# A change to a kernel

A Trainium2 kernel in raw Bass. Each change is traced through the code before it is run; then its result is given, and at the end why.

## The inputs

The reference program's inputs, by name, type and shape:

~~~text
L0_attn_a_x: float32 [8, 256, 128]
L0_attn_a_Mq: float32 [128, 512]
L0_attn_a_Mk: float32 [128, 512]
L0_attn_a_Mv: float32 [128, 128]
L0_attn_b_wq: float32 [128, 128]
L0_attn_b_w_down: float32 [128, 64]
L0_attn_b_wk_up: float32 [64, 128]
L0_attn_b_wv_up: float32 [64, 128]
L0_attn_b_wo: float32 [128, 128]
L0_ffn_w_gate: float32 [128, 8]
L0_ffn_b_gate: float32 [8]
L0_ffn_W1: float32 [8, 128, 512]
L0_ffn_b1: float32 [8, 512]
L0_ffn_W2: float32 [8, 512, 128]
L0_ffn_b2: float32 [8, 128]
~~~

## The kernel

This version passes the check below. Parts that the changes do not touch are left out, as marked.

~~~python
from contextlib import ExitStack
import numpy as np
import concourse.bass as bass
from concourse import mybir
ALU = mybir.AluOpType
ACT = mybir.ActivationFunctionType
AX = mybir.AxisListType
F32 = mybir.dt.float32
BF16 = mybir.dt.bfloat16
I32 = mybir.dt.int32
U32 = mybir.dt.uint32
P = 128
D = 128
B = 8
T = 256
NT = B * T // P
EPS = 1e-5
HA = 8
KA = 64
VA = D // HA
RT = T // HA
SCALE_A = 1.0 / 8.0
# ... lines 23 to 28 stand in the diff
HB = 16
DB = D // HB
LAT = 64
PAGE = 32
NPG = T // PAGE
SCALE_B = float(1.0 / np.sqrt(np.float32(DB)))
MASKED = -1e30
class Chain:
    def __init__(self, eng, sem):
        self.eng, self.sem, self.base, self.k = eng, sem, 0, 0
    def inc(self, ins):
        ins.then_inc(self.sem, 1)
        self.k += 1
    def wait(self):
        self.eng.wait_ge(self.sem, self.base + self.k)
# ... lines 44 to 48 left out
def build(nc, x_in, Mq_in, Mk_in, Mv_in, wq_in, wdown_in, wkup_in, wvup_in, wo_in,
          wg_in, bg_in, W1_in, b1_in, W2_in, b2_in, cst_in, sel_in, out, xs_dram):
    with ExitStack() as ctx:
        def sb(name, shape, dt=F32):
            return ctx.enter_context(nc.sbuf_tensor(name, shape, dt))
        def sem(name):
            return ctx.enter_context(nc.semaphore(name))
        x = sb("x", [P, NT, D])
        xnb = sb("xnb", [P, 2, 2, D])
        xnT = sb("xnT", [D, NT + 2, P])
# ... lines 59 to 63 left out
        ident = const("ident")
        stat = sb("stat", [P, 2, 2, 6])
        mv = sb("mv", [P, 2, 2, 2])
        rstd = sb("rstd", [P, 2, 2])
        consts = sb("consts", [P, 2, 2])
        Mq = sb("Mq", [D, HA * KA])
        Mk = sb("Mk", [D, HA * KA])
        Mv = sb("Mv", [D, HA * VA])
        xb = sb("xb", [D, 2, T])
        QT = sb("QT", [P, 2, HA, P])
        KT = sb("KT", [P, 2, 2, 4, HA, RT])
        Va = sb("Va", [P, 2, 2, HA * VA])
        E = sb("E", [P, 4, 2, 2, T])
        nmax = sb("nmax", [P, 4, 4])
        den = sb("den", [P, 4, 4])
# ... lines 79 to 87 stand in the diff
        zeros = sb("zeros", [P, D])
        lg = sb("lg", [P, 2, NE])
        lmax = sb("lmax", [P, 2])
        lsub = sb("lsub", [P, NT, NE])
        lexp = sb("lexp", [P, NT, NE])
        route_p = sb("route_p", [P, 2, NT])
        cand = sb("cand", [P, 2, NE])
        cmax = sb("cmax", [P, 2])
        onehot = sb("onehot", [P, 2, NE])
        pair = sb("pair", [P, NE])
        sofar = sb("sofar", [P, NE])
# ... lines 99 to 101 left out
        mine = sb("mine", [P, 2, NE])
        pos_f = sb("pos_f", [P, 2])
        pos = sb("pos", [P, NT], U32)
        posb = sb("posb", [P, 2, 2], U32)
        past = sb("past", [P, SLOTS, NE])
        expert_f = sb("expert_f", [P, SLOTS])
        expert = sb("expert", [P, SLOTS], I32)
        skip = sb("skip", [P, NE])
        skipped = sb("skipped", [P, SLOTS, NE])
        row_f = sb("row_f", [P, SLOTS])
# ... lines 112 to 118 stand in the diff
        sel = sb("sel", [P, HB, P], BF16)
        identb = sb("identb", [P, P], BF16)
        wq = sb("wq", [D, HB * DB])
        wdown = sb("wdown", [D, LAT])
        wkv = sb("wkv", [LAT, 2 * D])
        wo = sb("wo", [D, D])
        latT = sb("latT", [LAT, T])
        turn = sb("turn", [P, 2, 2, 2, D])
        rest = sb("rest", [P, 2, 2, D])
        rest2 = sb("rest2", [P, 2, 2, D])
# ... lines 129 to 143 left out
        kT = KT[:, :, :, :, :, :].rearrange("p a h s j i -> p (a h s j i)").bitcast(BF16).rearrange(
            "p (a n h t) -> p a n h t", a=2, h=2, t=T)
        Eb = E[:, :, :, :, :].rearrange("p s h c q -> p (s h c q)")[:, 0:2 * 3 * 512].rearrange(
            "p (a k c) -> p a k c", a=2, c=512)
        pb = [ctx.enter_context(nc.psum_tensor(f"bank{i}", [P, 512], F32)) for i in range(4)]
        S4 = ctx.enter_context(nc.psum_tensor("S4", [P, 4, 512], F32))
        S = [S4[:, 0:2, :], S4[:, 2:4, :]]
        loaded = sem("loaded")
        x_loaded = [sem(f"x_loaded{g}") for g in range(4)]
        stored = sem("stored")
# ... lines 154 to 160 stand in the diff
        a_evd = sem("a_evd")
        a_eva = sem("a_eva")
        a_scores = sem("a_scores")
        a_max = sem("a_max")
        a_exp = sem("a_exp")
        a_rden = sem("a_rden")
        a_vs = sem("a_vs")
        a_av = sem("a_av")
        a_ot = sem("a_ot")
        a_f = sem("a_f")
        a_x = sem("a_x")
# ... lines 172 to 180 stand in the diff
              ("const", "chain0", "zero", "xb", "p1", "latT", "turnq", "p2", "turnk", "v", "vb", "chain", "split", "rep", "tq", "qT", "tk",
               "kT", "kTa", "s", "max", "mchain", "ms", "mt", "mT", "st", "exp", "pv", "ot", "on", "rsum", "att",
               "at", "attT", "y", "x")}
        b_loaded = sem("b_loaded")
        sel_loaded = sem("sel_loaded")
        w_loaded = sem("w_loaded")
# ... lines 187 to 192 stand in the diff
            for u in range(2):
                mask = const(name)[:, 16 * u:16 * u + 16].unsqueeze(1).unsqueeze(1).to_broadcast([P, 2, HB, 16])
                copies.append((t[:, :, u, :, 48:64], mask))
        copies.append((identb[:, :], ident))
        def own(n, c):
            return n == 3 or (n == 1 and isinstance(c, int) and c >= B - 2)
        def normed(n, c, p):
            if own(n, c):
                return yg[:, 2 * c:2 * c + 2, :]
            return xnb[:, p, :, :]
        def waits(eng, s, value):
            if not isinstance(value, int) or value > 0:
                eng.wait_ge(s, value)
        def live(tile):
            return not isinstance(tile, int) or 0 <= tile < SLOTS
        def there(b):
            return not isinstance(b, int) or 0 <= b < B
        def b_rounds(eng, round_):
            for b in (-1, 0):
                round_(b, b % 2)
            with eng.Fori(0, 2) as h:
# ... lines 214 to 220 left out
        def b_parts(eng, chain, p, k):
# ... lines 222 to 226 left out
            if k == 0:
                flat = [turn[:, j, :, :, :].rearrange("p i u c -> p (i u c)") for j in range(2)]
                chain.inc(eng.tensor_tensor(rest[:, :, :, :].rearrange("p i u c -> p (i u c)"), flat[0], flat[1], ALU.add))
            for i in range(2):
                if k == 0:
                    chain.inc(eng.tensor_tensor(part(i, 0), view(turn[:, 0, :, :, :], i), view(turn[:, 1, :, :, :], i),
                                                ALU.add))
                elif k == 1:
                    chain.inc(eng.tensor_tensor(part(i, 1), view(rest, i), part(i, 0), ALU.subtract))
                    chain.inc(eng.tensor_tensor(view(rest2, i), view(rest, i), part(i, 0), ALU.subtract))
# ... lines 237 to 254 stand in the diff
        def _(sp):
            for g in range(4):
                sp.dma_start(x[:, 4 * g:4 * g + 4, :], x_view[:, 4 * g:4 * g + 4, :]).then_inc(x_loaded[g], 16)
            sp.dma_start(cst[:, :], cst_in).then_inc(loaded, 16)
            sp.dma_start(Mq[:, :], Mq_in).then_inc(loaded, 16)
            sp.dma_start(Mk[:, :], Mk_in).then_inc(loaded, 16)
            sp.dma_start(Mv[:, :], Mv_in).then_inc(loaded, 16)
            sp.dma_start(yg[:, :, :], sel_in.rearrange("p (h k) -> p h k", h=HB)).then_inc(sel_loaded, 16)
            sp.dma_start(wq[:, :], wq_in).then_inc(b_loaded, 16)
            sp.dma_start(wdown[:, :], wdown_in).then_inc(b_loaded, 16)
            sp.dma_start(wkv[:, 0:D], wkup_in).then_inc(b_loaded, 16)
            sp.dma_start(wkv[:, D:2 * D], wvup_in).then_inc(b_loaded, 16)
# ... lines 267 to 294 stand in the diff
                sp.wait_ge(ffn[1]["x"], 2 * c + 2)
                sp.dma_start(out_view[:, 2 * c:2 * c + 2, :], x[:, 2 * c:2 * c + 2, :]).then_inc(stored, 16)
            sp.wait_ge(stored, 16 * B)
        def evacuate_a(eng, p, i, bank):
            copy = eng.tensor_copy if eng.engine == mybir.EngineType.DVE else eng.copy
            j0 = 4 * bank
            if i == 0:
                src = pb[bank][:, :].rearrange("p (j t) -> p j t", j=4)
                if eng.engine == mybir.EngineType.DVE:
                    return eng.tensor_scalar(QT[:, p, j0:j0 + 4, :], src, SCALE_A, None, ALU.mult)
                return eng.mul(QT[:, p, j0:j0 + 4, :], src, SCALE_A)
# ... lines 306 to 309 left out
                        dst = KT[64 * h:64 * h + 64, p, h, :, j0 + jj:j0 + 4:2, :].rearrange("p s m i -> p m s i")
                        last = copy(dst, src[:, :, h, :].rearrange("p m (s i) -> p m s i", s=4))
                return last
            src = pb[bank][:, 0:HA * 32].rearrange("p (j c d) -> p j c d", j=HA, c=2)
            last = copy(Va[:, p, :, :].rearrange("p c (j d) -> p j c d", d=VA), src)
            return last
        @block.vector
        def _(dve):
            def norm_stats(n, c, p):
                s = norm[n]
# ... lines 320 to 326 stand in the diff
            def norm_apply(n, c, p):
                s = norm[n]
                dve.wait_ge(s["rstd"], c + 1)
                if own(n, c):
                    if n == 1:
                        dve.wait_ge(copied, len(copies))
                elif isinstance(c, int) and c < 2:
                    if n > 0:
                        dve.wait_ge(norm[n - 1]["xt"], B)
                        if n == 2:
                            dve.wait_ge(ffn[0][f"scat{p}"], 16 * (NT // 2 - 2))
                else:
                    dve.wait_ge(s["xt"], c - 1)
                    if n % 2:
                        dve.wait_ge(ffn[n // 2][f"scat{p}"], (c - p) * 16)
                for u in range(2):
                    last = dve.tensor_scalar(normed(n, c, p)[:, u, :], x[:, bass.ds(c * 2 + u, 1), :].squeeze(1),
                                             mv[:, p, u, 0:1], rstd[:, p, u:u + 1], ALU.subtract, ALU.mult)
                last.then_inc(s["xn"], 1)
            def route_logits(n, c, p, bank):
                f = ffn[n]
                chain = Chain(dve, f["chain1"])
                chain.restart(c * 7)
                dve.wait_ge(f["logits"], c + 1)
                chain.link(dve.tensor_tensor(lg[:, :, :], bank[:, 0:2 * NE].rearrange("p (t e) -> p t e", e=NE),
                                             bg[:, :].unsqueeze(1).to_broadcast([P, 2, NE]), ALU.add))
                chain.link(dve.tensor_reduce(lmax[:, :], lg[:, :, :], AX.X, ALU.max))
                lmb = lmax[:, :].unsqueeze(2).to_broadcast([P, 2, NE])
                chain.inc(dve.tensor_tensor(lsub[:, bass.ds(c * 2, 2), :], lg[:, :, :], lmb, ALU.subtract))
                chain.link(dve.tensor_tensor(cand[:, :, :], lg[:, :, :], lmb, ALU.is_equal))
                chain.link(dve.tensor_tensor(cand[:, :, :], cand[:, :, :],
                                             const("order").unsqueeze(1).to_broadcast([P, 2, NE]), ALU.mult))
                chain.link(dve.tensor_reduce(cmax[:, :], cand[:, :, :], AX.X, ALU.max))
                chain.link(dve.tensor_tensor(onehot[:, :, :], cand[:, :, :],
                                             cmax[:, :].unsqueeze(2).to_broadcast([P, 2, NE]), ALU.is_equal))
                assert chain.k == 7
                dve.tensor_tensor(pair[:, :], onehot[:, 0, :], onehot[:, 1, :], ALU.add).then_inc(f["counts"], 1)
            def route_places(n, c, p, bank):
                f = ffn[n]
                chain = Chain(dve, f["chain2"])
                chain.restart(c * 5)
                dve.wait_ge(f["rank"], c + 1)
                chain.link(dve.tensor_tensor(place[:, 0, :], bank[:, 2 * NE:3 * NE], const("region"), ALU.add))
                chain.link(dve.tensor_tensor(place[:, 1, :], place[:, 0, :], onehot[:, 0, :], ALU.add))
                chain.link(dve.tensor_tensor(mine[:, :, :], place[:, :, :], onehot[:, :, :], ALU.mult))
                chain.link(dve.tensor_reduce(pos_f[:, :], mine[:, :, :], AX.X, ALU.add))
                last = dve.tensor_copy(pos[:, bass.ds(c * 2, 2)], pos_f[:, :])
                if not own(2 * n + 1, c):
                    last = dve.tensor_copy(posb[:, p, :], pos_f[:, :])
                last.then_inc(f["pos"], 1)
                chain.link(dve.tensor_tensor(sofar[:, :], sofar[:, :], pair[:, :], ALU.add))
# ... lines 378 to 399 left out
            def a_step(b, hp, p, lag, nxt):
                g = b * 4 + hp
                dve.wait_ge(a_scores, g + 1)
                dve.tensor_reduce(nmax[:, hp, :], S4[:, 2 * (hp % 2):2 * (hp % 2) + 2, :]
# ... lines 404 to 432 left out
                dve.tensor_copy(OT[:, :, :, q, :], pb[2][:, 0:128].rearrange("p (h j i) -> p h j i", h=2, j=2)
                                ).then_inc(a_ot, 1)
            def a_add(b, bank=pb[3]):
                dve.wait_ge(a_f, b + 1)
                xs = x[:, bass.ds(b * 2, 2), :]
                dve.tensor_tensor(xs, xs, bank[:, 0:256].rearrange("p (h c) -> p h c", h=2), ALU.add
                                  ).then_inc(a_x, 1)
            dve.wait_ge(a_zero, 2)
            for i in range(3):
                a_evacuate(0, 0, i)
# ... lines 443 to 449 stand in the diff
                for hp in range(4):
                    a_step(h * 2 + 4, hp, 0, True, True)
            for hp in range(4):
                a_step(7, hp, 1, True, False)
            a_recip(31, 3)
            norm_apply(1, 6, 0)
            a_outT(30, 2)
            route_logits(0, 5, 1, pb[3])
            a_outT(31, 3)
            route_places(0, 5, 1, pb[3])
# ... lines 460 to 467 left out
            def ffn_table(n):
# ... lines 469 to 471 left out
                dve.wait_ge(f["totals"], 1)
                link(dve.tensor_tensor(above[:, :, :], pb[3][:, 3 * NE:4 * NE].unsqueeze(2).to_broadcast([P, NE, NT]),
                                       const("steps").unsqueeze(1).to_broadcast([P, NE, NT]), ALU.is_gt))
                link(dve.tensor_reduce(tiles[:, 0, :], above[:, :, :], AX.X, ALU.add))
                link(dve.tensor_tensor_scan(tiles[:, 1, :], const("ones")[:, 0:NE], tiles[:, 0, :], 0.0,
                                            ALU.mult, ALU.add))
                chain.inc(dve.tensor_tensor(past[:, :, :],
                                            const("slots").unsqueeze(2).to_broadcast([P, SLOTS, NE]),
                                            tiles[:, 1, :].unsqueeze(1).to_broadcast([P, SLOTS, NE]), ALU.is_ge))
                link(dve.tensor_scalar(skip[:, :], tiles[:, 0, :], -float(P), float(REGION), ALU.mult, ALU.add))
                chain.inc(dve.tensor_reduce(expert_f[:, :], past[:, :, :], AX.X, ALU.add))
                link(dve.tensor_tensor(skipped[:, :, 0:NE - 1], past[:, :, 0:NE - 1],
                                       skip[:, 0:NE - 1].unsqueeze(1).to_broadcast([P, SLOTS, NE - 1]), ALU.mult))
                chain.inc(dve.tensor_scalar(expert[:, :], expert_f[:, :], float(NE - 1), None, ALU.min))
                link(dve.tensor_reduce(row_f[:, :], skipped[:, :, 0:NE - 1], AX.X, ALU.add))
                dve.scalar_tensor_tensor(out=row[:, :], in0=const("slots"), scalar=float(P), in1=row_f[:, :],
                                         op0=ALU.mult, op1=ALU.add).then_inc(f["table"], 1)
            def ffn_weights(n):
                f = ffn[n]
                chain = Chain(dve, f["chain"])
                chain.restart(9)
                dve.wait_ge(f["exp"], 2)
                chain.link(dve.tensor_reduce(route_p[:, 1, :], lexp[:, :, :], AX.X, ALU.add))
                chain.link(dve.reciprocal(route_p[:, 0, :], route_p[:, 1, :]))
# ... lines 496 to 502 stand in the diff
                        dve.wait_ge(f["xt"], s + 2)
                        waits(dve, f["h"], s)
# ... lines 505 to 523 stand in the diff
                for t in (2 * c, 2 * c + 1):
                    dve.scalar_tensor_tensor(out=x[:, t, :], in0=yg[:, t, :], scalar=route_p[:, 0, t:t + 1],
                                             in1=x[:, t, :], op0=ALU.mult, op1=ALU.add).then_inc(f["x"], 1)
            dve.wait_ge(ffn[0]["chain1"], 7 * B)
            dve.sem_inc(ffn[0]["exp"], 1)
            ffn_table(0)
            ffn_weights(0)
            ffn_tiles(0)
            def b_turn(b, i, src, done):
                dve.wait_ge(bs["latT"] if i == 0 else bs["v"], b + 1)
                cos = const("cos").rearrange("p (u d) -> p u d", u=2)
                sin = const("sin").rearrange("p (u r) -> p u r", u=2)
                for u in range(2):
                    v = src(u).rearrange("p (h d) -> p h d", d=DB)
                    o = [turn[:, k, i, u, :].rearrange("p (h d) -> p h d", d=DB) for k in range(2)]
                    c = cos[:, u, :].unsqueeze(1).to_broadcast([P, HB, DB])
                    sn = sin[:, u, 0:DB].unsqueeze(1).to_broadcast([P, HB, DB])
# ... lines 541 to 548 left out
            def b_repeat(b, p):
                dve.wait_ge(bs["split"], b + 1)
                waits(dve, bs["tk"], b * 2 - 2)
                for t, hi, mid in ((qs, (0, 1), (2, 3)), (ks, (0, 2), (1, 3))):
                    v = t[:, p, :, :, :].rearrange("p u h c -> p (u h) c")
                    dst = v[:, :, 8 * hi[1]:8 * hi[1] + 32].rearrange("p n (m d) -> p n m d", d=8)[:, :, 0:4:3, :]
                    dve.tensor_copy(dst, v[:, :, 0:8].unsqueeze(2).to_broadcast([P, 2 * HB, 2, 8]))
                    last = dve.tensor_copy(v[:, :, 8 * mid[1]:8 * mid[1] + 8], v[:, :, 8 * mid[0]:8 * mid[0] + 8])
                last.then_inc(bs["rep"], 1)
            def b_max(b, q):
                if q == 0:
                    waits(dve, bs["ms"], b)
# ... lines 561 to 566 left out
                dve.tensor_reduce(nm[:, 0, 4 * q:4 * q + 4], S4[:, 3, :].rearrange("p (h k) -> p h k", h=4),
                                  AX.X, ALU.max, negate=True).then_inc(bs["max"], 1)
            def b_normal(b, u):
# ... lines 570 to 573 left out
                waits(dve, bs["at"], b)
                dve.tensor_tensor(att[:, u, :].rearrange("p (h d) -> p h d", d=DB), o[:, :, 0:DB],
                                  rsum[:, u, :].unsqueeze(2).to_broadcast([P, HB, DB]), ALU.mult
# ... lines 577 to 585 left out
            def b_round(b, p):
# ... lines 587 to 621 left out
                if l:
                    dve.wait_ge(bs["at"], b)
# ... lines 624 to 630 left out
                if l:
                    dve.wait_ge(bs["y"], b)
                    xs = x[:, bass.ds((b - 1) * 2, 2), :]
                    dve.tensor_tensor(xs, xs, pb[1][:, 0:T].rearrange("p (u c) -> p u c", u=2), ALU.add
# ... lines 635 to 661 left out
            dve.sem_inc(bs["split"], 1)
# ... lines 663 to 668 left out
            dve.wait_ge(ffn[1]["chain1"], 7 * B)
            dve.sem_inc(ffn[1]["exp"], 1)
# ... lines 671 to 676 left out
        def _(act):
            def norm_out(n, c, p, bank):
                s = norm[n]
                act.wait_ge(s["xt"], c + 1)
# ... lines 681 to 684 left out
                else:
                    dst = xnT[:, 2 * c:2 * c + 2, :]
                act.copy(dst, bank[:, 0:T].rearrange("p (t c) -> p t c", t=2)).then_inc(s["xnT"], 1)
# ... lines 688 to 692 left out
            def a_step(b, hp, p, lag, nxt):
# ... lines 694 to 698 left out
                for h in range(2):
                    for c in range(2):
                        k = 2 * h + c
                        last = act.activation(E[:, hp, h, c, :], S[hp % 2][:, h, c * T:(c + 1) * T], ACT.Exp,
                                              bias=nmax[:, hp, k:k + 1], accum_out=den[:, hp, k:k + 1])
# ... lines 704 to 721 left out
            with act.Fori(0, 2) as h:
                for hp in range(4):
                    a_step(h * 2 + 3, hp, 1, True, True)
                for hp in range(4):
                    a_step(h * 2 + 4, hp, 0, True, True)
            for hp in range(4):
                a_step(7, hp, 1, True, False)
            def ffn_exp(n):
                f = ffn[n]
                act.wait_ge(f["exp"], 1)
# ... lines 732 to 750 stand in the diff
            ffn_tiles(0)
            def b_latent(b):
                act.wait_ge(bs["p1"], b + 1)
                waits(act, bs["p2"], b)
                act.copy(latT[:, :], pb[0][0:LAT, T:2 * T]).then_inc(bs["latT"], 1)
            def b_v(b, p):
                act.wait_ge(bs["p2"], b + 1)
                src = pb[0][:, :].rearrange("p (u i h d) -> p u i h d", u=2, i=2, d=DB)
                waits(act, bs["vb"], b - 1)
                act.copy(vst[:, p, :, :].rearrange("p u (h d) -> p u h d", d=DB), src[:, :, 1, :, :]).then_inc(bs["v"], 1)
# ... lines 761 to 768 left out
            def b_exp(b, q):
                act.wait_ge(bs["st"], b * 4 + q + 1)
                waits(act, bs["pv"], b * 4 + q - 1)
                act.activation(Eb[:, q % 2, :, :], S4[:, 0:3, :], ACT.Exp, scale=SCALE_B).then_inc(bs["exp"], 1)
# ... lines 773 to 801 left out
            def b_router(b, point):
                h = router_at(b, point)
                if h is not None:
# ... lines 805 to 814 left out
        def _(pool):
            pool.memset(zeros[:, :], 0.0).then_inc(pool_const, 1)
            pool.memset(consts[:, 0, :], EPS).then_inc(pool_const, 1)
            pool.memset(consts[:, 1, :], -0.5).then_inc(pool_const, 1)
            pool.memset(sofar[:, :], 0.0).then_inc(pool_const, 1)
            pool.memset(xnT[:, NT:NT + 2, :], 0.0).then_inc(pool_const, 1)
            pool.wait_ge(pool_const, 5)
            def inverse_deviation(n, c, p):
                s = norm[n]
                pool.wait_ge(s["mv"], c + 1)
                pool.tensor_tensor(rstd[:, p, :], mv[:, p, :, 1], consts[:, 0, :], ALU.add).then_inc(s["vareps"], 1)
                pool.wait_ge(s["vareps"], c + 1)
                pool.tensor_tensor(rstd[:, p, :], rstd[:, p, :], consts[:, 1, :], ALU.pow).then_inc(s["rstd"], 1)
# ... lines 828 to 834 stand in the diff
                                            in_=normed(2 * n + 1, c, p)[:, u, :], in_offset=None).then_inc(f[f"scat{p}"], 16)
            for c in range(3):
                inverse_deviation(0, c, c % 2)
                if c == 1:
                    pool.memset(KT[:, 1, :, :, :, :], 0.0).then_inc(a_zero, 1)
            pool.memset(Vb[:, :, :, :, :], 0.0).then_inc(bs["const"], 1)
            pool.memset(ms[:, :, :], 0.0).then_inc(bs["const"], 1)
            pool.wait_ge(bs["const"], 2)
            pool.memset(Vb[:, :, :, :, DB:DB + 1], 1.0).then_inc(bs["const"], 1)
            def a_stage(b, p):
                pool.tensor_tensor(xb[:, p, :].rearrange("p (u t) -> p u t", u=2), xnT[:, bass.ds(b * 2, 2), :],
                                   zeros[:, :].unsqueeze(1).to_broadcast([P, 2, P]), ALU.add).then_inc(a_xb, 1)
            def a_values(g, q, p, reuse):
# ... lines 848 to 850 left out
                v = Va[:, p, :, :].unsqueeze(1).to_broadcast([P, 2, 2, HA * VA])
                r = rden[:, q, :].rearrange("p (h c) -> p h c", h=2).unsqueeze(3).to_broadcast([P, 2, 2, HA * VA])
                pool.tensor_tensor(vs[:, q, :, :, :], v, r, ALU.mult).then_inc(a_vs, 1)
            def a_batch(b, p, lag, ahead):
                for hp in range(4):
                    if hp == 0:
                        pool.wait_ge(a_evd, b * 3 + 3)
                    if hp == (3 if isinstance(b, int) and b < 3 else 0) and ahead:
                        pool.wait_ge(a_proj, b * 5 + 5)
                        if isinstance(b, int):
                            pool.wait_ge(norm[0]["xnT"], b + 3)
# ... lines 862 to 872 left out
            with pool.Fori(0, 2) as h:
# ... lines 874 to 882 left out
            pool.wait_ge(ffn[0]["totals"], 1)
            pool.memset(sofar[:, :], 0.0).then_inc(pool_const, 1)
            def gather(n, c):
                f = ffn[n]
                for t in (2 * c, 2 * c + 1):
                    pool.indirect_dma_start(out=yg[:, t, :], out_offset=None, in_=xs_dram,
                                            in_offset=bass.IndirectOffsetOnAxis(pos[:, t:t + 1], 0)
                                            ).then_inc(gathered[c], 16)
            def all_out(n):
                f = ffn[n]
                pool.wait_ge(f["out0"], 16 * ((SLOTS + 1) // 2))
                pool.wait_ge(f["out1"], 16 * (SLOTS // 2))
# ... lines 895 to 900 left out
            def b_stage(b, p):
                pool.tensor_tensor(xb[:, p, :].rearrange("p (u t) -> p u t", u=2), xnT[:, bass.ds(b * 2, 2), :],
                                   zeros[:, :].unsqueeze(1).to_broadcast([P, 2, P]), ALU.add).then_inc(bs["xb"], 1)
            def b_split(b, p):
# ... lines 905 to 910 left out
                waits(pool, bs["tk"], b * 2 - 2)
# ... lines 912 to 914 left out
                pool.sem_inc(bs["split"], 1)
            def b_maxima(b):
# ... lines 917 to 919 left out
                waits(pool, bs["mt"], b)
                parts = ms[:, :, 0:3 * HB].rearrange("p u (h k) -> p u h k", k=3)
                chain.link(pool.tensor_tensor(
                    parts[:, :, :, 0], nm[:, :, :], zeros[:, 0:2 * HB].rearrange("p (u h) -> p u h", u=2), ALU.add))
# ... lines 924 to 926 left out
                pool.sem_inc(bs["ms"], 1)
            def b_place_v(b, p):
                pool.wait_ge(bs["v"], b + 1)
                waits(pool, bs["pv"], b * 4 - 4)
                z = zeros[:, :].rearrange("p (h d) -> p h d", d=DB)
                for u in range(2):
                    last = pool.tensor_tensor(Vb[:, p, u, :, 0:DB], vst[:, p, u, :].rearrange("p (h d) -> p h d", d=DB), z,
                                              ALU.add)
# ... lines 935 to 963 left out
            pool.wait_ge(norm[2]["xnT"], B)
# ... lines 965 to 973 left out
        def _(pe):
            def norm_transpose(n, c, p, bank):
                s = norm[n]
                pe.wait_ge(s["xn"], c + 1)
                if n % 2 == 0 and not (n == 0 and c < 2):
                    waits(pe, s["xnT"], c - (0 if n == 0 else 1))
                for u in range(2):
                    last = pe.transpose(bank[:, u * P:(u + 1) * P], normed(n, c, p)[:, u, :], ident)
                last.then_inc(s["xt"], 1)
            def logits(n, c, p, bank):
                pe.wait_ge(norm[2 * n + 1]["xnT"], c + 1)
                for u in range(2):
                    last = pe.matmul(bank[:, u * NE:(u + 1) * NE], xnTb[:, p, u, :], wg[:, :], start=True, stop=True)
                last.then_inc(ffn[n]["logits"], 1)
            def ranks(n, c, bank):
                f = ffn[n]
                pe.wait_ge(f["counts"], c + 1)
                waits(pe, f["chain2"], c * 5)
                pe.matmul(bank[:, 2 * NE:3 * NE], const("ones"), sofar[:, :], start=True, stop=False)
                pe.matmul(bank[:, 2 * NE:3 * NE], const("before"), pair[:, :], start=False, stop=True
                          ).then_inc(f["rank"], 1)
            def totals(n):
                f = ffn[n]
                pe.wait_ge(f["chain2"], 5 * B)
                pe.matmul(pb[3][:, 3 * NE:4 * NE], const("ones"), sofar[:, :], start=True, stop=True
                          ).then_inc(f["totals"], 1)
# ... lines 1000 to 1002 left out
            def a_project(b, p, i, free):
                if i == 0:
                    if isinstance(b, int) and b < 2:
                        pe.wait_ge(norm[0]["xnT"], b + 1)
# ... lines 1007 to 1050 left out
            def a_step(b, hp, p, lag, nxt):
# ... lines 1052 to 1063 left out
                if hp == 0 and there(b - 3): logits(0, b - 3, 1 - p, pb[3])
# ... lines 1065 to 1070 left out
                if hp == 2 and lag:
                    if there(b - 3):
                        pe.wait_ge(ffn[0]["pos"], b - 2)
                    if isinstance(b, int) and b == 1:
                        pe.wait_ge(norm[0]["xnT"], B)
                    a_final(b - 1)
                if hp >= 2 or lag:
                    if not (hp == 2 and not lag):
                        pe.wait_ge(a_ot, g - 2)
                    a_values_out(g - 2, (hp + 2) % 4)
                if isinstance(b, int) and 4 * b + hp + 2 < B:
                    norm_transpose(0, 4 * b + hp + 2, hp % 2, pb[3])
            pe.wait_ge(pool_const, 5)
            for i in range(3):
                a_project(0, 0, i, i > 0)
# ... lines 1086 to 1092 stand in the diff
                for hp in range(4):
                    a_step(h * 2 + 4, hp, 0, True, True)
            for hp in range(4):
                a_step(7, hp, 1, True, False)
            pe.wait_ge(a_ot, 30)
            a_values_out(30, 2)
            logits(0, 5, 1, pb[3])
            norm_transpose(1, 6, 0, pb[1])
            pe.wait_ge(a_ot, 31)
            a_values_out(31, 3)
            ranks(0, 5, pb[3])
            a_final(7, pb[0])
            pe.wait_ge(ffn[0]["pos"], 6)
            logits(0, 6, 0, pb[3])
            ranks(0, 6, pb[3])
            pe.wait_ge(norm[1]["xnT"], 7)
            norm_transpose(1, 7, 1, pb[1])
            pe.wait_ge(ffn[0]["pos"], 7)
            logits(0, 7, 1, pb[3])
            ranks(0, 7, pb[3])
            totals(0)
# ... lines 1114 to 1123 stand in the diff
                        if isinstance(s, int):
                            pe.wait_ge(f[f"in{1 - par}"], 16 * ((s + 1) // 2 + 1))
                        else:
                            pe.wait_ge(f[f"in{1 - par}"], (s + 1 - (1 - par)) * 8 + 16)
# ... lines 1128 to 1153 stand in the diff
                    pe.wait_ge(norm[2]["xnT"], b + 1)
                else:
                    pe.wait_ge(bs["xb"], b - 1)
                for u in range(2):
                    pe.matmul(pb[0][:, u * D:(u + 1) * D], xb[:, p, u * P:(u + 1) * P], wq[:, :], start=True, stop=True)
                pe.matmul(pb[0][0:LAT, T:2 * T], wdown[:, :], xb[:, p, :], start=True, stop=True).then_inc(bs["p1"], 1)
            def b_kv(b):
                pe.wait_ge(bs["latT"], b + 1)
                pe.wait_ge(bs["turnq"], b + 1)
                for u in range(2):
# ... lines 1164 to 1181 left out
            def b_scores(b, p, q):
# ... lines 1183 to 1185 left out
                before = (b * 4 + q) * 3 - 2
                for d in range(2):
                    n = 2 * q + d
                    waits(pe, bs["max"], before + d)
                    pe.matmul(pb[2 + d][:, :], qT[:, p, n, P:T], kT[:, p, n, :, :], start=True, stop=True
                              ).then_inc(bs["s"], 1)
                waits(pe, bs["max"], before + 2)
                for d in range(2):
                    n = 2 * q + d
                    last = pe.matmul(S4[:, 3, d * T:(d + 1) * T], qT[:, p, n, 0:P], kT[:, p, n, :, 0:P],
# ... lines 1196 to 1200 left out
            def b_scoresT(b, p, q):
                if q == 0:
                    pe.wait_ge(bs["mT"], b + 1)
                waits(pe, bs["exp"], b * 4 + q)
                for d in range(2):
                    for h in range(2):
                        n, hh = 2 * q + d, 4 * q + 2 * d + h
                        dst = S4[:, d, h * T:(h + 1) * T]
                        pe.matmul(dst, kT[:, p, n, h, 0:P], qT[:, p, n, :], start=True, stop=False)
                        pe.matmul(dst, sel[:, hh, :], mT[:, :, :], start=False, stop=True)
                        dst = S4[:, 2, (2 * d + h) * P:(2 * d + h + 1) * P]
# ... lines 1212 to 1214 left out
            def b_values(b, p, q):
                if q == 0:
                    pe.wait_ge(bs["vb"], b + 1)
                pe.wait_ge(bs["exp"], b * 4 + q + 1)
# ... lines 1219 to 1225 left out
            def b_natural(b, p, u):
                if u == 0:
                    pe.wait_ge(bs["ot"], b * 4 + 4)
                for q in range(4):
                    last = pe.transpose(pb[1][:, q * P:(q + 1) * P], OTb[:, p, q, u * P:(u + 1) * P], ident)
                last.then_inc(bs["on"], 1)
            def b_round(b, p):
# ... lines 1233 to 1241 left out
                if l:
                    waits(pe, bs["x"], b - 1)
# ... lines 1244 to 1252 left out
                if n and router_at(b, 0) is not None:
                    pe.wait_ge(norm[3]["xnT"], router_at(b, 0))
                    waits(pe, ffn[1]["pos"], router_at(b, 0) - 1)
# ... lines 1256 to 1260 left out
                if c:
                    waits(pe, bs["att"], b * 2 - 1)
# ... lines 1263 to 1277 left out
                if l:
                    pe.wait_ge(bs["att"], b * 2)
                    if c: pe.wait_ge(bs["ot"], b * 4 + 2)
                    for u in range(2):
                        last = pe.transpose(pb[1][:, u * P:(u + 1) * P], att[:, u, :], ident)
                    last.then_inc(bs["at"], 1)
# ... lines 1284 to 1306 left out
            def router_first(h):
# ... lines 1308 to 1313 left out
                if there(h - 2):
                    waits(pe, ffn[1]["pos"], h - 2)
                    logits(1, h - 2, h % 2, pb[3])
                if there(h - 1):
                    waits(pe, norm[3]["xnT"], h - 1)
# ... lines 1319 to 1343 left out
            totals(1)
            ffn_tiles(1)
def _constants():
    i = np.arange(P)
    cols = {}
    cols["ident"] = np.eye(P)
# ... lines 1350 to 1364 left out
    cols["slots"] = np.tile(np.arange(SLOTS), (P, 1))
    cols["ones"] = np.ones((P, P))
    cols["before"] = np.triu(np.ones((P, P)), 1)
# ... lines 1368 to 1380 left out
def kernel(**inputs):
# ... lines 1382 to 1390 left out
    xs = nc.dram_tensor("slots", (ROWS, D), F32).ap()
# ... lines 1392 to 1394 left out
~~~

## The check

Each version is built for the chip and then run in the instruction-level simulator with its race detector on. The run must end, and the outputs must be finite and agree with the reference within bounds. A version can fail by a data race, a semaphore race, a deadlock, NaN or inf, wrong values, a read of memory that it has not written, or a refusal by the build. The simulator fills memory that was never written with NaN and refuses most reads of bytes that still belong to an earlier tile.

## Change 1, to the kernel above

~~~diff
--- before.py
+++ after.py
@@ -23,6 +23,7 @@
 NE = 8
 MLP = 512
 MC = MLP // P
+NW = 3
 SLOTS = NT + NE - 1
 REGION = NT * P
 ROWS = NE * REGION + (SLOTS - NT) * P
@@ -79,9 +80,9 @@
         rden = sb("rden", [P, 4, 4])
         vs = sb("vs", [P, 4, 2, 2, HA * VA])
         OT = sb("OT", [P, 2, 2, 4, RT])
-        W1 = sb("W1", [D, NE, MLP])
+        W1 = sb("W1", [D, NW, MLP])
         W2 = sb("W2", [P, NE, MC, D])
-        b1 = sb("b1", [P, NE, MLP])
+        b1 = sb("b1", [P, NE, MC])
         b2 = sb("b2", [P, NE, D])
         wg = sb("wg", [D, NE])
         bg = sb("bg", [P, NE])
@@ -112,7 +113,6 @@
         row = sb("row", [P, SLOTS], I32)
         xg = sb("xg", [P, 2, D])
         xgT = sb("xgT", [D, 2, P])
-        hb = sb("hb", [P, 2, MLP])
         hT = sb("hT", [P, 2, MC, P])
         yo = sb("yo", [P, 2, D])
         yg = sb("yg", [P, NT, D])
@@ -154,7 +154,7 @@
         norm = []
         for n in range(4):
             norm.append({k: sem(f"n{n}_{k}") for k in
-                         ("stats", "go", "mv", "vareps", "rstd", "xn", "xt", "xnT")})
+                         ("stats", "mv", "vareps", "rstd", "xn", "xt", "xnT")})
         a_zero = sem("a_zero")
         a_xb = sem("a_xb")
         a_proj = sem("a_proj")
@@ -172,9 +172,9 @@
         ffn = []
         for n in range(2):
             ffn.append({k: sem(f"f{n}_{k}") for k in
-                        ("logits", "chain", "chain1", "chain2", "exp", "counts", "rank", "totals", "pos", "go",
+                        ("logits", "chain", "chain1", "chain2", "exp", "counts", "rank", "totals", "pos",
                          "table", "scat0", "scat1",
-                         "in0", "in1", "xt", "xgT", "h", "hb", "ht", "hT", "y", "yo",
+                         "in0", "in1", "w0", "w1", "w2", "xt", "xgT", "h", "hTa", "hTd", "y", "yo",
                          "out0", "out1", "x")})
         gathered = [sem(f"gathered{c}") for c in range(B)]
         bs = {k: sem(f"b_{k}") for k in
@@ -187,6 +187,8 @@
         pool_const = sem("pool_const")
         copied = sem("copied")
         slots_zero = sem("slots_zero")
+        dve_go = sem("dve_go")
+        pool_go = sem("pool_go")
         block = ctx.enter_context(nc.Block())
         copies = [(sel[:, 4 * k:4 * k + 4, :], yg[:, 4 * k:4 * k + 4, :]) for k in range(4)]
         for t, name in ((qs, "qmask"), (ks, "kmask")):
@@ -237,18 +239,20 @@
                 else:
                     chain.inc(eng.tensor_tensor(part(i, 2), view(rest2, i), part(i, 1), ALU.subtract))
             chain.wait()
-        def slot_steps(eng, step, last):
+        def hidden(par, c):
+            return S4[:, 2 * par + c // 2, (c % 2) * P:(c % 2 + 1) * P]
+        def slot_steps(eng, step, last, first=-1):
             held = None
-            for s in range(-1, 3):
-                held = step(s, s % 2, held)
+            for s in range(first, 3):
+                held = step(s, s % 6, s // NW, held)
             each = 6
             with eng.Fori(0, (SLOTS - 5) // each) as k:
                 held = None
                 for i in range(each):
-                    held = step(k * each + (3 + i), (3 + i) % 2, held)
+                    held = step(k * each + (3 + i), (3 + i) % 6, k * (each // NW) + (3 + i) // NW, held)
             held = None
             for s in range(SLOTS - 2, last + 1):
-                held = step(s, s % 2, held)
+                held = step(s, s % 6, s // NW, held)
         x_view = x_in.rearrange("b (u p) d -> p (b u) d", p=P)
         out_view = out.rearrange("b (u p) d -> p (b u) d", p=P)
         @block.sync
@@ -267,28 +271,30 @@
             sp.dma_start(wo[:, :], wo_in).then_inc(b_loaded, 16)
             sp.dma_start(wg[:, :], wg_in).then_inc(w_loaded, 16)
             sp.dma_start(bg[:, :], bg_in.unsqueeze(0).to_broadcast([P, NE])).then_inc(w_loaded, 16)
-            sp.dma_start(W1[:, :, :], W1_in.rearrange("e d m -> d e m")).then_inc(w_loaded, 16)
             sp.dma_start(W2[:, :, :, :], W2_in.rearrange("e (c p) d -> p e c d", p=P)).then_inc(w_loaded, 16)
-            sp.dma_start(b1[:, :, :], b1_in.unsqueeze(0).to_broadcast([P, NE, MLP])).then_inc(w_loaded, 16)
+            sp.dma_start(b1[:, :, :].rearrange("p e c -> p (e c)"), b1_in.rearrange("e (c p) -> p (e c)", p=P), allow_slow_non_contiguous=True).then_inc(w_loaded, 16)
             sp.dma_start(b2[:, :, :], b2_in.unsqueeze(0).to_broadcast([P, NE, D])).then_inc(w_loaded, 16)
             sp.wait_ge(pool_const, 1)
             sp.dma_start(xs_dram.rearrange("(s p) d -> p s d", p=P),
                          zeros[:, :].unsqueeze(1).to_broadcast([P, ROWS // P, D])).then_inc(slots_zero, 16)
             def ffn_loads(n):
                 f = ffn[n]
+                sp.wait_ge(f["table"], 1)
+                def weights(s, m):
+                    e = sp.value_load(expert[0:1, bass.ds(s, 1)], min_val=0, max_val=NE - 1)
+                    waits(sp, f["h"], s - (NW - 1))
+                    sp.dma_start(W1[:, m % NW, :], W1_in[bass.ds(e, 1), :, :].squeeze(0)).then_inc(f[f"w{m % NW}"], 16)
+                def step(s, m, w, held):
+                    at = sp.value_load(row[0:1, bass.ds(s, 1)], min_val=0, max_val=ROWS - P)
+                    waits(sp, f["xt"], s - 1)
+                    sp.dma_start(xg[:, m % 2, :], xs_dram[bass.ds(at, P), :]).then_inc(f[f"in{m % 2}"], 16)
+                    if live(s + 2):
+                        weights(s + 2, m + 2)
+                weights(0, 0)
+                weights(1, 1)
                 sp.wait_ge(f["scat0"], 16 * NT // 2)
                 sp.wait_ge(f["scat1"], 16 * NT // 2)
-                sp.wait_ge(f["table"], 1)
-                def load(s, par):
-                    at = sp.value_load(row[0:1, bass.ds(s, 1)], min_val=0, max_val=ROWS - P)
-                    waits(sp, f["xt"], s - 1)
-                    sp.dma_start(xg[:, par, :], xs_dram[bass.ds(at, P), :]).then_inc(f[f"in{par}"], 16)
-                load(0, 0)
-                load(1, 1)
-                with sp.Fori(1, SLOTS // 2) as k:
-                    load(k * 2, 0)
-                    load(k * 2 + 1, 1)
-                load(SLOTS - 1, 0)
+                slot_steps(sp, step, SLOTS - 1, 0)
             ffn_loads(0)
             ffn_loads(1)
             for c in range(B):
@@ -320,7 +326,7 @@
                 for u in range(2):
                     dve.bn_stats(stat[:, p, u, :], x[:, bass.ds(c * 2 + u, 1), :].squeeze(1)).then_inc(s["stats"], 1)
                 dve.wait_ge(s["stats"], c * 2 + 2)
-                dve.sem_inc(s["go"], 1)
+                dve.sem_inc(dve_go, 1)
                 for u in range(2):
                     last = dve.bn_aggr(mv[:, p, u, :], stat[:, p, u, :])
                 last.then_inc(s["mv"], 1)
@@ -443,7 +449,7 @@
             for b in range(3):
                 for hp in range(4):
                     a_step(b, hp, b % 2, b > 0, True)
-            dve.wait_ge(w_loaded, 96)
+            dve.wait_ge(w_loaded, 80)
             with dve.Fori(0, 2) as h:
                 for hp in range(4):
                     a_step(h * 2 + 3, hp, 1, True, True)
@@ -496,7 +502,11 @@
             def ffn_tiles(n):
                 f = ffn[n]
                 dve.wait_ge(f["table"], 1)
-                def step(s, par, held):
+                def step(s, m, w, held):
+                    par, before = m % 2, held
+                    e = None
+                    if live(s - 1) and before is None:
+                        before = dve.value_load(expert[0:1, bass.ds(s - 1, 1)], min_val=0, max_val=NE - 1)
                     if live(s):
                         e = dve.value_load(expert[0:1, bass.ds(s, 1)], min_val=0, max_val=NE - 1)
                     if live(s + 1):
@@ -505,19 +515,21 @@
                         dve.tensor_copy(xgT[:, 1 - par, :], pb[0][:, 0:P]).then_inc(f["xgT"], 1)
                     if live(s):
                         dve.wait_ge(f["h"], s + 1)
-                        waits(dve, f["ht"], s - 1)
-                        dve.tensor_tensor(hb[:, par, :], S4[:, par, :], b1[:, bass.ds(e, 1), :].squeeze(1), ALU.add
-                                          ).then_inc(f["hb"], 1)
-                    if live(s - 2):
-                        e2 = dve.value_load(expert[0:1, bass.ds(s - 2, 1)], min_val=0, max_val=NE - 1)
-                        dve.wait_ge(f["y"], s - 1)
+                        waits(dve, f["y"], s - 1)
+                        for c in range(MC // 2, MC):
+                            last = dve.tensor_scalar(hT[:, par, c, :], hidden(par, c),
+                                                     b1[:, bass.ds(e, 1), c:c + 1].squeeze(1), 0.0, ALU.add, ALU.max)
+                        last.then_inc(f["hTd"], 1)
+                    if live(s - 1):
+                        dve.wait_ge(f["y"], s)
                         if isinstance(s, int):
-                            waits(dve, f[f"out{par}"], 16 * ((s - 2) // 2))
+                            waits(dve, f[f"out{1 - par}"], 16 * ((s - 1) // 2))
                         else:
-                            dve.wait_ge(f[f"out{par}"], (s - 2 - par) * 8)
-                        dve.tensor_tensor(yo[:, par, :], pb[1 + par][:, 0:D], b2[:, bass.ds(e2, 1), :].squeeze(1),
+                            dve.wait_ge(f[f"out{1 - par}"], (s - 1 - (1 - par)) * 8)
+                        dve.tensor_tensor(yo[:, 1 - par, :], pb[2 - par][:, 0:D], b2[:, bass.ds(before, 1), :].squeeze(1),
                                           ALU.add).then_inc(f["yo"], 1)
-                slot_steps(dve, step, SLOTS + 1)
+                    return e
+                slot_steps(dve, step, SLOTS)
             def ffn_add(n, c):
                 f = ffn[n]
                 dve.wait_ge(gathered[c], 32 * n + 32)
@@ -732,19 +744,24 @@
                 act.activation(lexp[:, :, :], lsub[:, :, :], ACT.Exp).then_inc(f["exp"], 1)
             def ffn_tiles(n):
                 f = ffn[n]
-                def step(s, par, held):
-                    if live(s - 3):
-                        at = act.value_load(row[0:1, bass.ds(s - 3, 1)], min_val=0, max_val=ROWS - P)
-                    if live(s - 1):
-                        act.wait_ge(f["ht"], s)
-                        waits(act, f["y"], s - 2)
-                        act.activation(hT[:, 1 - par, :, :], S4[:, 3 - par, :].rearrange("p (c t) -> p c t", c=MC),
-                                       ACT.Relu).then_inc(f["hT"], 1)
-                    if live(s - 3):
-                        act.wait_ge(f["yo"], s - 2)
-                        act.dma_start(xs_dram[bass.ds(at, P), :], yo[:, 1 - par, :]
-                                      ).then_inc(f[f"out{1 - par}"], 16)
-                slot_steps(act, step, SLOTS + 2)
+                def step(s, m, w, held):
+                    par = m % 2
+                    if live(s):
+                        e = act.value_load(expert[0:1, bass.ds(s, 1)], min_val=0, max_val=NE - 1)
+                    if live(s - 2):
+                        at = act.value_load(row[0:1, bass.ds(s - 2, 1)], min_val=0, max_val=ROWS - P)
+                    if live(s):
+                        act.wait_ge(f["h"], s + 1)
+                        waits(act, f["y"], s - 1)
+                        for c in range(MC // 2):
+                            last = act.activation(hT[:, par, c, :], hidden(par, c), ACT.Relu,
+                                                  bias=b1[:, bass.ds(e, 1), c:c + 1].squeeze(1))
+                        last.then_inc(f["hTa"], 1)
+                    if live(s - 2):
+                        act.wait_ge(f["yo"], s - 1)
+                        act.dma_start(xs_dram[bass.ds(at, P), :], yo[:, par, :]).then_inc(f[f"out{par}"], 16)
+                act.wait_ge(f["table"], 1)
+                slot_steps(act, step, SLOTS + 1)
             norm_out(1, 6, 0, pb[1])
             norm_out(1, 7, 1, pb[1])
             ffn_exp(0)
@@ -828,7 +845,7 @@
             def scatter(n, c, p):
                 f = ffn[n]
                 pool.wait_ge(f["pos"], c + 1)
-                pool.sem_inc(f["go"], 1)
+                pool.sem_inc(pool_go, 1)
                 for u in range(2):
                     place = pos[:, 2 * c + u:2 * c + u + 1] if own(2 * n + 1, c) else posb[:, p, u:u + 1]
                     pool.indirect_dma_start(out=xs_dram, out_offset=bass.IndirectOffsetOnAxis(place, 0),
@@ -1086,7 +1103,7 @@
             for b in range(3):
                 for hp in range(4):
                     a_step(b, hp, b % 2, b > 0, True)
-            pe.wait_ge(w_loaded, 96)
+            pe.wait_ge(w_loaded, 80)
             with pe.Fori(0, 2) as h:
                 for hp in range(4):
                     a_step(h * 2 + 3, hp, 1, True, True)
@@ -1114,10 +1131,11 @@
             def ffn_tiles(n):
                 f = ffn[n]
                 pe.wait_ge(f["table"], 1)
-                def step(s, par, held):
-                    e, before, e2 = None, *(held or (None, None))
-                    if live(s - 2) and e2 is None:
-                        e2 = pe.value_load(expert[0:1, bass.ds(s - 2, 1)], min_val=0, max_val=NE - 1)
+                def step(s, m, w, held):
+                    par, before = m % 2, held
+                    e = None
+                    if live(s - 1) and before is None:
+                        before = pe.value_load(expert[0:1, bass.ds(s - 1, 1)], min_val=0, max_val=NE - 1)
                     if live(s):
                         e = pe.value_load(expert[0:1, bass.ds(s, 1)], min_val=0, max_val=NE - 1)
                     if live(s + 1):
@@ -1128,26 +1146,24 @@
                         waits(pe, f["xgT"], s + 1)
                         pe.transpose(pb[0][:, 0:P], xg[:, 1 - par, :], ident).then_inc(f["xt"], 1)
                     if live(s):
+                        pe.wait_ge(f[f"w{m % NW}"], w * 16 + 16)
                         pe.wait_ge(f["xgT"], s + 1)
-                        waits(pe, f["hb"], s - 1)
-                        pe.matmul(S4[:, par, :], xgT[:, par, :], W1[:, bass.ds(e, 1), :].squeeze(1), start=True, stop=True
-                                  ).then_inc(f["h"], 1)
+                        waits(pe, f["hTa"], s - 1)
+                        waits(pe, f["hTd"], s - 1)
+                        for c in range(MC):
+                            last = pe.matmul(hidden(par, c), W1[:, m % NW, c * P:(c + 1) * P], xgT[:, par, :],
+                                             start=True, stop=True)
+                        last.then_inc(f["h"], 1)
                     if live(s - 1):
-                        pe.wait_ge(f["hb"], s)
-                        waits(pe, f["hT"], s - 2)
+                        pe.wait_ge(f["hTa"], s)
+                        pe.wait_ge(f["hTd"], s)
+                        waits(pe, f["yo"], s - 2)
                         for c in range(MC):
-                            last = pe.transpose(S4[:, 3 - par, c * P:(c + 1) * P],
-                                                hb[:, 1 - par, c * P:(c + 1) * P], ident)
-                        last.then_inc(f["ht"], 1)
-                    if live(s - 2):
-                        pe.wait_ge(f["hT"], s - 1)
-                        waits(pe, f["yo"], s - 3)
-                        for c in range(MC):
-                            last = pe.matmul(pb[1 + par][:, 0:D], hT[:, par, c, :],
-                                             W2[:, bass.ds(e2, 1), c, :].squeeze(1), start=(c == 0), stop=(c == MC - 1))
+                            last = pe.matmul(pb[2 - par][:, 0:D], hT[:, 1 - par, c, :],
+                                             W2[:, bass.ds(before, 1), c, :].squeeze(1), start=(c == 0), stop=(c == MC - 1))
                         last.then_inc(f["y"], 1)
-                    return e, before
-                slot_steps(pe, step, SLOTS + 1)
+                    return e
+                slot_steps(pe, step, SLOTS)
             ffn_tiles(0)
             def b_q(b, p):
                 if isinstance(b, int) and b < 2:
~~~

### Trace

1. The hunks in order.
 - `NW = 3` is added.
 - `W1` goes from [D, 8, 512] to [D, 3, 512], and `b1` from [P, 8, 512] to [P, 8, 4].
 - `hb` is removed.
 - The semaphores `go`, `hb`, `ht`, `hT` go; `w0..w2`, `hTa`, `hTd`, `dve_go`, `pool_go` come.
 - `hidden(par, c)` maps onto S4, and `slot_steps` passes m = s % 6 and w = s // 3.
 - SP: the W1 preload goes, `b1` is loaded transposed, and `ffn_loads` streams W1 per slot.
 - DVE: `go` is renamed, 96 becomes 80, and `ffn_tiles` evacuates chunks 2 and 3 and adds b2 one step earlier.
 - ACT: `ffn_tiles` evacuates chunks 0 and 1 with a bias and stores one step earlier.
 - Pool: `go` is renamed.
 - PE: 96 becomes 80, `ffn_tiles` makes four matmuls into S4, and the transposes of `hb` go.

2. Space and semaphore count. W1, b1 and hb shrink, so SBUF only gains room. Removed names: four norm `go`, two ffn `go`, and three names in each of two ffn dicts, 12 in all. Added: five names in each of two dicts plus two, 12 in all. The count is unchanged.

3. `dve_go` and `pool_go`. Each is incremented from one engine only (`norm_stats` on DVE, `scatter` on Pool). No printed line waits on either, so no wait can be met by the wrong increment.

4. Load count. DMAs left on `w_loaded`: wg, bg, W2, b1, b2, which is 5 × 16 = 80. Both printed waits use 80, the full total, so every load has landed.

5. b1 layout. `b1_in.rearrange("e (c p) -> p (e c)", p=P)` has element (p, e, c) at e·512 + c·128 + p. The strides of e (512) and c (128, count 4) merge into one of 128 with count 32. The destination is [P, 32], shapes equal. The elements are single 4-byte runs: 4096 descriptors, 256 per engine over 16 engines, below the 65,535 that the Trainium skill's page on DMA gives. The slow pattern is flagged by `allow_slow_non_contiguous=True`; whether the builder knows that keyword cannot be read from the printed lines.

6. `slot_steps` by hand, SLOTS = 23. First s = -1..2. The Fori has (23-5)//6 = 3 trips, s = 3..20. The tail starts at 21. In the loop w = 2k + (3+i)//3; at k = 1, i = 4, s = 13 and w = 2 + 2 = 4 = 13//3. m = 7 % 6 = 1, and 13 % 6 = 1. Since 6 is a multiple of 2 and of 3, m % 2 and m % 3 equal s % 2 and s % 3.

7. Could W1 be overwritten while PE still reads it? `waits(sp, f["h"], s - (NW - 1))` for slot 3 waits h >= 1, after slot 0's matmuls, the last readers of W1[:, 0]. For slot 22 it waits h >= 20, so slot 19 (same 22 % 3 = 1) is done. SP's steps issue weights s+2: step 0 gives 2, step 20 gives 22, and at 21 `live(23)` is false. Each slot is loaded once. For n = 1 the first loads follow `sp.wait_ge(f["table"], 1)`; DVE posts that long after its own waits on ffn 0's `h`.

8. Could two DMAs share a w semaphore in flight? Slot s+3 is issued after h >= s+1, and PE raised that only after `pe.wait_ge(f[f"w{m % NW}"], w * 16 + 16)`. The earlier 16 is therefore complete: slot 0 wants 16 of w0, slot 3 wants 32, slot 21 wants 7·16 + 16 = 128, the eighth load. The Trainium skill's DMA page warns about shared semaphores; here only one load per semaphore is ever in flight.

9. `xg` loads. `waits(sp, f["xt"], s - 1)` orders slot s after the transpose of slot s-2, which used the same half. The scatter waits still precede the first read of `xs_dram`; only `weights(0)` and `weights(1)` run ahead of them, and they read `W1_in` alone.

10. `expert` read by SP and ACT. It is written with `chain.inc`; the following `link` for `row_f` and the final `row` write come later in the chain, and only then does `table` rise. The body of `link` is left out, but DVE's own passing reads after `table` need the same landed value. SP and ACT both wait `table` first.

11. PSUM placement. par 0 uses S4 banks 0 and 1, par 1 banks 2 and 3. Chunks 0 and 1 lie in bank 2·par (ACT), chunks 2 and 3 in bank 2·par + 1 (DVE), so the two readers never share a bank. Each matmul writes 128 columns, one bank, as a single group; a start that clears bits of the bank harms nothing since nothing accumulates there. PE refills for slot s after `hTa` and `hTd` >= s-1, i.e. slot s-2 evacuated. At s = 0 and 1 there is no wait, and earlier S4 readers precede `table` through the attention results.

12. Arithmetic. `pe.matmul(hidden(par, c), W1[...c*P...], xgT[:, par, :])` gives W1 chunkᵀ · xgᵀ, hidden on partitions and tokens on columns. The bias b1[p, e, c] is b1[e, c·128+p], per partition. ACT computes Relu(x + b); DVE computes add, then max with 0.0. hT then is lhsT against W2[p, e, c, :], yielding tokens by D. The removed transposes are replaced exactly.

13. Operand legality. DVE reads one PSUM tensor plus a [P, 1] fp32 scalar, and ACT takes a [P, 1] bias pointer, as the Trainium skill's pages on both engines allow. Is a pointer with a register offset (`bass.ds(e, 1)`) accepted? The Trainium skill does not say; printed pointer scalars are static, so a small build risk remains.

14. `hT` reuse. Slot s writes half par after `y` >= s-1, so slot s-2's output matmuls are done. PE reads after both `hTa` and `hTd` >= s, so both halves are complete.

15. Output. Slot s-1 uses bank pb[2 - par] = pb[1 + (1-par)]. PE waits `yo` >= s-2, slot s-3 copied. DVE waits `out{1-par}` >= 16·((s-1)//2): for slot 4 (s = 5), 32, the stores of slots 0 and 2. The dynamic form for s = 9, par 1 gives (8-0)·8 = 64 = 16·4. ACT stores slot s-2 from `yo[:, par]` after `yo` >= s-1. The last trips are DVE and PE 23 and ACT 24, so totals are 12 and 11 stores, as `all_out` wants.

16. `held`. PE and DVE return e, used next as `before`. At s = 3 of a loop trip and at s = 21 held is None, so expert[s-1] is loaded. At s = 0 `live(-1)` is false; at s = 23 held comes from s = 22. W2 and b2 get the right expert.

17. Deadlock. PE step s runs xt(s+1), h(s), y(s-1). DVE runs xgT(s+1), hTd(s), yo(s-1); ACT runs hTa(s), store(s-2). h(s) needs xgT(s) from DVE step s-1. hTd(s) needs h(s) and y(s-2). y(s-1) needs hTa(s-1), hTd(s-1) and yo(s-3), all earlier. SP's weights(s+2) wait h(s-1), before which PE needs `in` of slot s; SP issued that load just before. At start: load 0, w2, load 1, then w3 waits h >= 1, which needs only loads 0 and 1. No cycle.

18. After the tiles. PE's last y waits `hTa` and `hTd` >= 23, so S4 is free before the latent attention. Other uses of the shrunk names could hide in left-out lines; none is printed.

19. Forecast. The riskiest access is the W1 refill, closed by `waits(sp, f["h"], s - (NW - 1))`. What remains is builder acceptance of a register-indexed bias pointer and of the slow DMA. The version is expected to pass.

Verdict before the run: it passes the check (chance of passing: 82 in 100).

### Result

The version passed the check. It also gave the right result on a Trainium2 chip.

## Why change 1 passed

A near version read memory that it had not written, or went out of bounds:

~~~text
RuntimeError: Attempt to read data for sbuf tensor expert (id: 54) accessed memory that's uninitialized
~~~

From that version to this one:

~~~diff
--- before.py
+++ after.py
@@ -761,4 +761,5 @@
                         act.wait_ge(f["yo"], s - 1)
                         act.dma_start(xs_dram[bass.ds(at, P), :], yo[:, par, :]).then_inc(f[f"out{par}"], 16)
+                act.wait_ge(f["table"], 1)
                 slot_steps(act, step, SLOTS + 1)
             norm_out(1, 6, 0, pb[1])
~~~

The new ACT `step` opens at s = 0 with `act.value_load(expert[0:1, bass.ds(s, 1)], ...)`, ahead of its own first wait on `f["h"]`. Only `act.wait_ge(f["table"], 1)`, placed before `slot_steps`, stands between that read and DVE's writing of `expert` in `ffn_table`. ACT's printed work just before, `ffn_exp`, waits on `exp`; for n = 0 DVE runs `dve.sem_inc(ffn[0]["exp"], 1)` before `ffn_table(0)`, so that wait orders nothing about the table.

The near version differs in that one line, and its message names `expert` as uninitialized: a read too early, most likely ACT's at slot 0.

The kernel before the change needed no such line. ACT read only `row`, first at s = 3, after `act.wait_ge(f["ht"], s)` at s = 1; PE raises `ht` only after `pe.wait_ge(f["table"], 1)`. The wait on `h` would give the same cover, but it now follows the load. DVE, PE and SP already wait on `table`, or write it.

The deciding rule comes from the code and the message: the read must follow a wait that covers the write. What the near version would do on a chip is not run.

The trace in hindsight. The forecast was right. Step 10 decided it: "SP and ACT both wait `table` first". It did not say that ACT's load precedes every other wait in its step, and step 19 named the W1 refill as the riskiest access instead; the near version shows it was ACT's `expert` read.

Step 17 is false in "which needs only loads 0 and 1": h(0) also needs `w0` at 16, by `pe.wait_ge(f[f"w{m % NW}"], w * 16 + 16)`. That load is issued earlier, by `weights(0, 0)`, so the absence of a cycle stands. Step 9's "they read `W1_in` alone" leaves out that `weights` also loads `expert`; SP's wait on `table`, which comes first, covers that read.

Steps 10 and 18 rest partly on left-out lines. The pass settles the doubts of steps 5 and 13: the builder took the slow DMA keyword and the register-indexed bias pointer.

To carry over. When an engine's loop gains a register load of a table written by another engine, check that a wait that covers the table's write comes before that load; waits later in the same step do not cover it.
